# A change to a kernel

A Trainium2 kernel in Tile. Each change is traced through the code before it is run; then its result is given, and at the end why.

## The inputs

The reference program's inputs, by name, type and shape:

~~~text
L0_attn_x: float32 [4, 512, 512]
L0_attn_W_DQ: float32 [128, 512]
L0_attn_W_UQ: float32 [2048, 128]
L0_attn_W_QR: float32 [1024, 128]
L0_attn_W_DKV: float32 [128, 512]
L0_attn_W_UK: float32 [2048, 128]
L0_attn_W_UV: float32 [2048, 128]
L0_attn_W_KR: float32 [64, 512]
L0_attn_W_O: float32 [512, 2048]
L0_ffn_W1: float32 [7, 512, 512]
L0_ffn_Wg: float32 [7, 512, 512]
L0_ffn_W2: float32 [7, 512, 512]
L0_ffn_Ws1: float32 [512, 512]
L0_ffn_Wsg: float32 [512, 512]
L0_ffn_Ws2: float32 [512, 512]
L0_ffn_gate_w: float32 [512, 7]
L0_ffn_gate_b: float32 [7]
L0_ffn_biases: float32 [7]
~~~

## The kernel

This version passes the check below. Parts that the changes do not touch are left out, as marked.

~~~python
import math
from contextlib import ExitStack, nullcontext
import concourse.bass as bass
import concourse.tile as tile
from concourse import mybir
from concourse.bass import ts
from concourse.masks import make_identity, make_upper_triangular
from concourse._compat import with_exitstack
F32 = mybir.dt.float32
BF16 = mybir.dt.bfloat16
I32 = mybir.dt.int32
AF = mybir.ActivationFunctionType
ALU = mybir.AluOpType
AX = mybir.AxisListType
PSUM = bass.MemoryType.PSUM
P = 128
B, S, D = 4, 512, 512
NT = B * S
NTT = NT // P
TPB = S // P
DC = D // P
H, DH, DHR, LAT = 16, 128, 64, 128
NPAIR = H // 2
NE, TOPK, FF = 7, 3, 512
FC = FF // P
NUNIT = (NT * TOPK + NE * (S - 1)) // S
NBLK = NUNIT * TPB
SURE = NT * TOPK // S
GE = 32
LN_EPS = 1e-5
CLIP = 80.0
QK_SCALE = 1.0 / math.sqrt(DH + DHR)
PT_W = [S - kc * P for kc in range(TPB)]
@with_exitstack
# ... lines 35 to 58 left out
):
    nc = tc.nc
    keep = tc.keep_in_program_order
    x_f = x.rearrange("b s d -> (b s) d")
    out_f = out.rearrange("b s d -> (b s) d")
    const = ctx.enter_context(tc.tile_pool(name="const", bufs=1))
    ident = const.tile([P, P], F32, tag="ident", name="ident")
    make_identity(nc, ident)
    tri = const.tile([P, P], F32, tag="tri", name="tri")
    make_upper_triangular(nc, tri, 1.0, diag=True)
    ones = const.tile([P, P], F32, tag="ones", name="ones")
    nc.gpsimd.memset(ones, 1.0)
    one_row = const.tile([P, P], F32, tag="one_row", name="one_row")
    nc.gpsimd.memset(one_row, 0.0)
    for j in range(4):
        nc.gpsimd.memset(one_row[32 * j : 32 * j + 1, :], 1.0)
    acc = const.tile([P, NTT, D], F32, tag="acc", name="acc")
    xnT = const.tile([P, DC, NT], F32, tag="xnT", name="xnT")
    dram = ctx.enter_context(tc.tile_pool(name="dram", bufs=1, space=bass.MemoryType.DRAM))
    xn_d = dram.tile([NT * 4, D // 4], F32, tag="xn_d", name="xn_d")
    y_d = dram.tile([NBLK * P, D], F32, tag="y_d", name="y_d")
    m_d = dram.tile([H // 4, 7, P, D], F32, tag="m_d", name="m_d")
    pos_i = const.tile([P, NTT, TOPK], I32, tag="pos_i", name="pos_i")
    wk = const.tile([P, NTT, TOPK], F32, tag="wk", name="wk")
    idx_i = const.tile([P, 4, NBLK], I32, tag="idx_i", name="idx_i")
    es_i = const.tile([P, NUNIT], I32, tag="es_i", name="es_i")
    used_i = const.tile([P, 1], I32, tag="used_i", name="used_i")
    moe = ctx.enter_context(ExitStack())
    wb = moe.enter_context(tc.tile_pool(name="wb", bufs=1, side="right"))
    sw = moe.enter_context(tc.tile_pool(name="sw", bufs=1, side="right"))
    fps = moe.enter_context(tc.tile_pool(name="fps", bufs=2, space=PSUM))
    wbuf = [wb.tile([P, DC, D], F32, tag=f"w{i}", name=f"w{i}") for i in range(3)]
    wsum = [
        [wb.tile([P, 2, D // 2], F32, tag=f"f{i}_{k}", name=f"f{i}_{k}") for k in range(3)]
        for i in range(3)
    ]
    half = [slice(0, S // 2), slice(S // 2, S)]
    def rows(src):
        return src.rearrange("(c p) f -> p c f", p=P)
    def ffn_in(at, name, w, x_of, between):
        hp = fps.tile([P, S], F32, tag="h", name=f"h_{name}")
        gp = fps.tile([P, S], F32, tag="g", name=f"g_{name}")
        for ps, wt in ((hp, w[0]), (gp, w[1])):
            for f in range(FC):
                for c in range(DC):
                    keep(
                        nc.tensor.matmul(
                            ps[:, ts(f, P)],
                            wt[:, c, ts(f, P)],
                            x_of(c),
# ... lines 109 to 114 left out
        sl = sw.tile([P, S], F32, tag="v", name=f"sl_{name}", bufs=5)
# ... lines 116 to 119 left out
    def ffn_out(name, at_t, w, fix=lambda ins: None):
        yp = fps.tile([P, D], F32, tag="y", name=f"y_{name}")
        for f in range(FC):
            fix(
                nc.tensor.matmul(
                    yp, at_t[:, f, :], w[2][:, f, :], start=(f == 0), stop=(f == FC - 1)
                )
            )
        return yp
    def behind(eng):
        there = reversed(nc.cur_bb.bb.instructions)
        prev = next((i for i in there if i.engine == eng.engine), None)
        return tc.issue_after(prev) if prev is not None else nullcontext()
    def gather(blk, q):
        s, t = divmod(blk, TPB)
        if q == 0:
            xs[blk] = sw.tile([P, 4, P], F32, tag="xs", name=f"xs_{blk}", bufs=4)
        with behind(nc.gpsimd):
            nc.gpsimd.indirect_dma_start(
                out=xs[blk][:, q, :],
                out_offset=None,
                in_=xn_d[:, :],
                in_offset=bass.IndirectOffsetOnAxis(ap=idx_i[:, q, blk : blk + 1], axis=0),
                bounds_check=NT * 4 - 1,
            )
    xs, xT = {}, {}
    def turn(blk):
        s, t = divmod(blk, TPB)
        if t == 0:
            xT[s] = sw.tile([P, DC, S], F32, tag="x", name=f"xT_{s}") if s <= SURE else xT[SURE]
        to = xT[s][:, :, ts(t, P)].rearrange("p c (q i) -> p q c i", q=4)
        keep(nc.vector.transpose(to, xs.pop(blk).rearrange("p q (c j) -> p q c j", c=DC)))
    ORDER = (0, 1, 5, 4, 6, 2, 3)
    BANK = (0, 1, 2, 0, 2, 0, 0)
    def first_factors(add, sub, a11, a12, a21, a22, s1, s2, s4, s3):
        add(s1, a21, a22)
        sub(s2, s1, a11)
        sub(s4, a12, s2)
        sub(s3, a11, a21)
        return a11, a12, s4, a22, s1, s2, s3
    def second_factors(sub, b11, b12, b21, b22, t1, t2, t4, t3):
        sub(t1, b12, b11)
        sub(t2, b22, t1)
        sub(t4, b21, t2)
        sub(t3, b22, b12)
        return b11, b21, b22, t4, t1, t2, t3
    def seven(a, b, banks, then, fix=lambda ins: None):
        used = set()
        for p in ORDER:
# ... lines 169 to 183 left out
    last = [None]
    def load_in(dst, src):
        with tc.issue_after(last[0]) if last[0] is not None else nullcontext():
            last[0] = nc.sync.dma_start(dst, src).ins
    def load_unit(s, i, n):
        with tc.issue_after(last[0]) if last[0] is not None else nullcontext():
            e = nc.sync.value_load(es_i[0:1, s : s + 1], min_val=0, max_val=NE - 1)
            mine = (w1, wg, w2)[i][bass.ds(e, 1), :, :].rearrange("o d f -> (o d) f")
            last[0] = nc.sync.dma_start(wbuf[i][:, :, half[n]], rows(mine)[:, :, half[n]]).ins
    def turn4(dst, src, halves=False):
        for q in range(4):
            for r in range(4):
                to = dst[ts(r, 32), :, ts(q, 32)]
                if halves:
                    to = dst[ts(r, 32), :, ts(q // 2, 64)]
                    to = to.rearrange("f c (r i) -> f c i r", r=2)[:, :, ts(q % 2, 16), :]
                yield lambda to=to, q=q, r=r: keep(
                    nc.vector.transpose(to, src[ts(q, 32), :, ts(r, 32)])
                )
    V, G = nc.vector, nc.gpsimd
    def block(t):
        if len(t.shape) > 2:
            axes = " ".join("abc"[: len(t.shape) - 1])
            t = t.rearrange(f"p {axes} -> p ({axes})")
        return t.rearrange("p (j f) -> p j f", j=2)
    def blocks(t):
        return [[t[:, 2 * k : 2 * k + 2, half[n]] for n in range(2)] for k in range(2)]
    def banks_of(tag, name):
        ps = []
        for k, t in enumerate((tag, tag, "tp")):
            ps.append(block(fps.tile([P, S], F32, tag=t, name=f"{name}_{k}")))
        return ps
    def product(name, tag, a, w, done, hooks):
        banks = banks_of(tag, name)
        def kept(i, k):
            t = sw.tile([P, D], F32, tag="v", name=f"v{i}_{name}", bufs=5)
            keep(nc.scalar.copy(block(t), banks[k]))
            return block(t)
        copies = {0: (1, 0), 5: (2, 0), 4: (5, 2), 6: (3, 0)}
        sums = {1: 1, 2: 2, 3: 0}
        def then(p):
            if p in copies:
                done(copies[p][0], kept(*copies[p]))
            else:
                done(-p, banks[sums[p]])
            if p in hooks:
                hooks[p]()
        seven(a, w, banks, then, keep)
    def product_h(name, at, a, w, hooks={}, fix=lambda ins: None, more=G):
        (c11, c12), (c21, c22) = blocks(at)
        v = {}
        def silu(*blocks):
            for c in blocks:
                keep(nc.scalar.activation(c, c, AF.Silu))
        def done(i, src):
            v[i] = src
            if i == -1:
                fix(V.tensor_add(c11, src, v[1]))
            elif i == 3:
                silu(c11)
                fix(more.tensor_add(c22, v[3], v[5]))
            elif i == -2:
                fix(V.tensor_add(c12, src, v[2]))
            elif i == -3:
                silu(c12, c22)
                keep(nc.scalar.activation(c21, src, AF.Silu))
        product(f"h{name}", "h", a, w, done, hooks)
    def product_g(name, at, a, w, hooks={}, fix=lambda ins: None, more=G):
# ... lines 252 to 267 left out
        x = [block(sw.tile([P, S], F32, tag=f"as{i}", name=f"as{i}_{name}")) for i in (1, 2, 4)]
# ... lines 269 to 273 left out
    def act_tile(name):
        return sw.tile([P, FC, S], F32, tag="at", name=f"at_{name}")
    def feature_factors(i, add, sub):
        (a11, a21), (a12, a22) = blocks(wbuf[i])
        return first_factors(add, sub, a11, a12, a21, a22, *wsum[i], a21)
    def weight_factors(sub):
        (b11, b12), (b21, b22) = blocks(wbuf[2])
        return second_factors(sub, b11, b12, b21, b22, *wsum[2], b12)
    GATHER = (*range(10), *range(15, 21))
    fac, todo = {}, []
    rows_of, x_sums = {}, []
    def later(eng):
        def add(*t):
            todo.append(lambda: keep(eng.tensor_add(*t)))
        def sub(*t):
            todo.append(lambda: keep(eng.tensor_sub(*t)))
        return add, sub
    def do(n):
        for op in todo[:n]:
            op()
        del todo[:n]
    def unit_work(s, k, hi):
# ... lines 296 to 310 left out
        if n < hi:
# ... lines 312 to 319 left out
            if k in (18, 19, 20):
                if k == 18:
                    (b11, b12), (b21, b22) = blocks(xT[n])
                    if n <= SURE:
                        x_sums[:] = [
                            sw.tile([P, S], F32, tag=f"xt{i}", name=f"xt{i}_r{n}") for i in range(3)
# ... lines 326 to 331 left out
    def unit_hooks(s, stage, hi, work):
        def hook(i):
            return lambda: work(s, 7 * stage + i, hi)
        return {p: hook(i) for i, p in enumerate(ORDER)}
    with tc.tile_pool(name="rt", bufs=1) as rt, tc.tile_pool(name="fwork", bufs=2) as fw:
        gw = rt.tile([P, DC, GE], F32, tag="gw", name="gw")
        gb = rt.tile([P, NE], F32, tag="gb", name="gb")
        eb = rt.tile([P, NE], F32, tag="eb", name="eb")
        def load_x(g):
            keep(nc.sync.dma_start(acc[:, g, :], x_f[ts(g, P), :]))
        def center(mv, rs, t):
            return mv[:, t, 0:1], rs[:, t : t + 1], ALU.subtract, ALU.mult
        def norm(g0, n):
            return scaled(g0, n, *statistics(g0, n))
        def statistics(g0, n):
            mv = fw.tile([P, n, 2], F32, tag=f"mv{n}", name=f"mv_{g0}")
            for t in range(n):
                st = fw.tile([P, 6], F32, tag="st", name=f"st_{g0}_{t}")
                keep(nc.vector.bn_stats(st, acc[:, g0 + t, :]))
                keep(nc.vector.bn_aggr(mv[:, t, :], st))
            ve = fw.tile([P, n], F32, tag=f"ve{n}", name=f"ve_{g0}")
            keep(nc.vector.tensor_scalar_add(ve, mv[:, :, 1], LN_EPS))
            sd = fw.tile([P, n], F32, tag=f"sd{n}", name=f"sd_{g0}")
            keep(nc.scalar.activation(sd, ve, AF.Sqrt))
            return mv, ve, sd
        def scaled(g0, n, mv, ve, sd):
            r0 = fw.tile([P, n], F32, tag=f"r0{n}", name=f"r0_{g0}")
            keep(nc.vector.reciprocal(r0, sd))
            nt = fw.tile([P, n], F32, tag=f"nt{n}", name=f"nt_{g0}")
# ... lines 361 to 363 left out
            rs = fw.tile([P, n], F32, tag=f"rs{n}", name=f"rs_{g0}")
            keep(nc.vector.tensor_mul(rs, r0, nt))
            out = []
            for t in range(n):
                g = g0 + t
                if n == 1 or t % 2 == 0:
                    xp = fw.tile([P, 4, DC, 32], F32, tag="xp", name=f"xp_{g}")
                else:
                    xp = sw.tile([P, DC, P], F32, tag="xs", name=f"xp_{g}", bufs=4)
                    xp = xp.rearrange("p a (c j) -> p a c j", c=DC)
                if n == 1:
                    xn = sw.tile([P, D], F32, tag=("as1", "as2", "as4", "xt0")[g], name=f"xn_{g}")
# ... lines 376 to 386 left out
            xq = sw.tile([P, DC, S], F32, tag=tag, name=f"xq_{g0}")
# ... lines 388 to 393 left out
        def turn_batch(b, xq):
            for t in range(TPB):
                to = xnT[:, :, ts(b * TPB + t, P)].rearrange("p c (q i) -> p q c i", q=4)
                src = xq[:, ts(t, 4), :].rearrange("p q (c j) -> p q c j", c=DC)
                keep(nc.vector.transpose(to, src))
        def turn_x(g, xn):
            tp = fps.tile([P, DC, P], F32, tag="tp", name=f"xt_{g}")
            for c in range(DC):
                keep(nc.tensor.transpose(tp[:, c, :], xn[:, ts(c, P)], ident))
            keep(nc.scalar.copy(xnT[:, :, ts(g, P)], tp))
        def expert_of_unit(first, left, unit):
            per = [P, NUNIT, NE]
            cmp = rt.tile(per, F32, tag="cmp", name="cmp")
            es = rt.tile([P, 2, NUNIT], F32, tag="es", name="es")
# ... lines 408 to 415 left out
            full = rt.tile([P, NUNIT], F32, tag="full", name="full")
# ... lines 417 to 430 left out
            any_ = rt.tile([P, 2, NE], F32, tag="any", name="any")
            nc.vector.tensor_scalar(any_[:, 0, :], left, float(P), None, ALU.is_gt)
            nc.vector.tensor_scalar(any_[:, 1, :], left, 0.0, None, ALU.is_gt)
            n_any = rt.tile([P, 2], F32, tag="n_any", name="n_any")
            nc.vector.tensor_reduce(n_any, any_, AX.X, ALU.add)
            nc.vector.tensor_scalar(n_any[:, 1:2], n_any[:, 1:2], -1.0, None, ALU.add)
            most = rt.tile([P, 1], F32, tag="most", name="most")
# ... lines 438 to 440 left out
        def routing():
            lgT_ps = fps.tile([P, S], F32, tag="tp", name="lgT_ps")
# ... lines 443 to 453 left out
            lgT = rt.tile([P, S], F32, tag="lgT", name="lgT")
            nc.vector.tensor_copy(lgT, lgT_ps)
            yield
            lg = fps.tile([P, TPB, P], F32, tag="tp", name="lg")
# ... lines 458 to 460 left out
            def t3(tag, dt=F32):
                return rt.tile(full, dt, tag=tag, name=tag)
            def t2(tag):
                return rt.tile([P, NTT], F32, tag=tag, name=tag)
            def over_e(a):
                return a[:, :, None].to_broadcast(full)
            def over_g(a):
                return a[:, None, :].to_broadcast(full)
# ... lines 469 to 486 left out
            before = rt.tile([P, NTT, NE, NE], F32, tag="before", name="before")
# ... lines 488 to 515 left out
            all_b = rt.tile([P, NE], BF16, tag="all_b", name="all_b")
            nc.vector.tensor_copy(all_b, src[:, NTT - 1, :])
            yield
            ps = fps.tile([P, NTT, NE], F32, tag="tp", name="pos_ps")
            keep(nc.tensor.matmul(ps, below_b, sel_b, start=True, stop=False))
            keep(nc.tensor.matmul(ps, ones_b, exc_b, start=False, stop=True))
            tot = fps.tile([P, NE], F32, tag="g", name="tot_ps")
            keep(nc.tensor.matmul(tot, ones_b, all_b, start=True, stop=True))
            tot_s = rt.tile([P, NE], F32, tag="tot_s", name="tot_s")
            nc.vector.tensor_copy(tot_s, tot)
            big = rt.tile([P, NE, B], F32, tag="big", name="big")
# ... lines 527 to 532 left out
            ns = rt.tile([P, NE], F32, tag="ns", name="ns")
            nc.vector.tensor_reduce(ns, big, AX.X, ALU.add)
            first = rt.tile([P, NE + 1], F32, tag="first", name="first")
# ... lines 536 to 538 left out
            left = rt.tile([P, NE], F32, tag="left", name="left")
            nc.vector.scalar_tensor_tensor(left, ns, -float(S), tot_s, ALU.mult, ALU.add)
            key = rt.tile([P, NE], F32, tag="key", name="key")
            nc.vector.scalar_tensor_tensor(key, left, 8.0, blk_n[:, :NE], ALU.mult, ALU.subtract)
            more = rt.tile([P, NE, NE], F32, tag="more", name="more")
# ... lines 544 to 549 left out
            unit = rt.tile([P, NE], F32, tag="unit", name="unit")
            nc.vector.tensor_reduce(unit, more, AX.X, ALU.add)
            nc.vector.tensor_scalar(unit, unit, first[:, NE : NE + 1], None, ALU.add)
            off = rt.tile([P, 3, NE], F32, tag="off", name="off")
# ... lines 554 to 570 left out
            posk = rt.tile([P, NTT, TOPK], F32, tag="posk", name="posk")
# ... lines 572 to 581 left out
            ri = rt.tile(pick, I32, tag="ri", name="ri")
            si = rt.tile(pick, I32, tag="si", name="si")
            nc.vector.tensor_scalar(ri, pos_i, P - 1, None, ALU.bitwise_and)
            nc.vector.tensor_scalar(si, pos_i, 7, None, ALU.logical_shift_right)
            rf = rt.tile(pick, F32, tag="rf", name="rf")
            sf = rt.tile(pick, F32, tag="sf", name="sf")
# ... lines 588 to 590 left out
            for q in range(4):
                gs = slice(q * TPB, (q + 1) * TPB)
                oh = [P, TPB, TOPK, P]
                ohr = fw.tile(oh, BF16, tag="ohr", name=f"ohr_{q}", bufs=1)
# ... lines 595 to 601 left out
                ohs = fw.tile([P, TPB, TOPK, 2, NBLK], BF16, tag="ohs", name=f"ohs_{q}", bufs=1)
                eq = fw.tile(os_, F32, tag="eq", name=f"eq_{q}", bufs=1)
# ... lines 604 to 617 left out
                if tok is None:
                    tok = fps.tile([P, 2, NBLK], F32, tag="tp", name="tok_ps")
# ... lines 620 to 630 left out
            tg = rt.tile([P, NBLK], F32, tag="tg", name="tg")
# ... lines 632 to 637 left out
            tq = fps.tile([P, 4, NBLK], F32, tag="tp", name="tq")
# ... lines 639 to 643 left out
        def shared_in(g, between):
            at = fw.tile([P, FC, P], F32, tag="at1", name=f"at_s{g}")
            return ffn_in(at, f"s{g}", shared, lambda c: xnT[:, c, ts(g, P)], between)
        def shared_out(g, at, fix=lambda ins: None):
            yp = ffn_out(f"s{g}", at, shared, fix)
            fix(nc.vector.tensor_add(acc[:, g, :], yp, acc[:, g, :]))
        def tokens(b):
            (b11, b12), (b21, b22) = blocks(xnT[:, :, ts(b, S)])
            x, ops = [], []
            def place(i):
                t = sw if i < 3 else fw
                x.append(block(t.tile([P, S], F32, tag=f"xt{i}", name=f"xt{i}_{b}", bufs=1)))
                return x[-1]
            def sub(*t):
                keep(V.tensor_sub(*t))
# ... lines 659 to 668 left out
        def parts_of(b):
            it = tokens(b)
            return lambda: next(it)
        def product_y(b, a, w, hooks={}, fix=lambda ins: None):
            def c(t, n):
                g = b * TPB + 2 * t
                return acc[:, g : g + 2, half[n]]
            to = {1: c(0, 0), -1: c(0, 0), 2: c(0, 1), -2: c(0, 1)}
            to.update({5: c(1, 1), 3: c(1, 1), -3: c(1, 0)})
            def done(i, src):
                eng = G if i > 0 else V
                fix(eng.tensor_add(to[i], src, to[i]))
            product(f"ys{b}", "y", a, w, done, hooks)
        def load(dst, src):
            keep(nc.sync.dma_start(dst, src))
        load_x(0)
# ... lines 685 to 692 left out
        warm = fps.tile([P, TPB, P], F32, tag="y", name="warm")
        for i in range(13):
            keep(nc.tensor.matmul(warm[:, i % TPB, :], ident, ident, start=True, stop=True))
        below_b = rt.tile([P, P], BF16, tag="below_b", name="below_b")
        make_upper_triangular(nc, below_b, 1.0, diag=False)
        ones_b = rt.tile([P, P], BF16, tag="ones_b", name="ones_b")
        nc.gpsimd.memset(ones_b, 1.0)
        row_n = rt.tile([P, P], F32, tag="row_n", name="row_n")
        blk_n = rt.tile([P, NBLK], F32, tag="blk_n", name="blk_n")
        by512 = rt.tile([P, B], F32, tag="by512", name="by512")
        part_n = rt.tile([P, 1], F32, tag="part_n", name="part_n")
        for t, n, step, mul in (
            (row_n, P, 1, 0), (blk_n, NBLK, 1, 0), (by512, B, S, 0), (part_n, 1, 1, 1)
        ):
# ... lines 707 to 710 left out
        quarter_i = rt.tile([P, 1], I32, tag="quarter_i", name="quarter_i")
        quarter_n = rt.tile([P, 1], F32, tag="quarter_n", name="quarter_n")
        row_of = rt.tile([P, 4, 4, 32], F32, tag="row_of", name="row_of")
# ... lines 714 to 717 left out
        none = rt.tile([P, P], F32, tag="none", name="none")
        nc.gpsimd.memset(none, 0.0)
        nc.gpsimd.memset(gw, 0.0)
        tiles = {0: norm(0, 1)}
        turn_x(0, tiles[0])
        tiles[1] = norm(1, 1)
        def between_0():
            tiles[2] = norm(2, 1)
            turn_x(1, tiles[1])
            tiles[3] = norm(3, 1)
            for g in range(2 * TPB, NTT):
                load_x(g)
            load(gw[:, :, :NE], gate_w.rearrange("(c p) e -> p c e", p=P))
            load(gb, gate_b[None, :].to_broadcast([P, NE]))
            load(eb, biases[None, :].to_broadcast([P, NE]))
        def between():
            if t + 1 < TPB:
                turn_x(t + 1, tiles[t + 1])
                xq[t] = norm(t * TPB, TPB)
            else:
                stats[3] = statistics(3 * TPB, TPB)
                turn_batch(1, xq.pop(1))
        stats = {}
        at, xq = None, {}
# ... lines 742 to 747 left out
        def route():
            next(parts)
        def gadd(*t):
            return G.tensor_add(*t)
        def gsub(*t):
            return G.tensor_sub(*t)
# ... lines 754 to 771 left out
        def route_and_sums():
            route()
            x_of()
# ... lines 775 to 777 left out
        at_2 = fw.tile([P, FC, S], F32, tag="at2", name="at_s2", bufs=1)
# ... lines 779 to 789 left out
        def gathers(n):
            for t, q in wanted[:n]:
                gather(t, q)
            del wanted[:n]
        def first_gathers():
            route()
            gathers(2)
        one, two = (lambda n=n: gathers(n) for n in (1, 2))
# ... lines 798 to 807 left out
    aw = ctx.enter_context(tc.tile_pool(name="aw", bufs=1))
    dqT = aw.tile([P, DC, LAT], F32, tag="dqT", name="dqT")
    dkvT = aw.tile([P, DC, LAT], F32, tag="dkvT", name="dkvT")
    krT = aw.tile([P, DC, P], F32, tag="krT", name="krT")
    qrT = aw.tile([P, NPAIR, P], F32, tag="qrT", name="qrT")
    a_h = aw.tile([P, H, LAT], F32, tag="a_h", name="a_h")
    stage = ExitStack()
    sg = stage.enter_context(tc.tile_pool(name="stage", bufs=1))
    def unit_out(s, a, w, hooks):
        def to(t, n):
            at = (s * TPB + 2 * t) * P
            return y_d[at : at + 2 * P, half[n]].rearrange("(j p) f -> p j f", p=P)
        v = {}
        def done(i, src):
# ... lines 822 to 831 left out
            elif i == -3:
                t = block(sw.tile([P, D], F32, tag="v", name=f"v4_r{s}", bufs=5))
# ... lines 834 to 836 left out
    def quarters(name, n=4):
        t = sg.tile([P, DC, n, 32], F32, tag="in", name=f"in_{name}", bufs=2)
        return t, [t[ts(a, 32)] for a in range(4)]
    def nothing():
        pass
    def turn_quarters(dst, t):
        to = dst.rearrange("p c (q i) -> p (c q) i", q=4)
        turned = lambda: keep(nc.vector.transpose(to, t.rearrange("p c q j -> p (c q) j")))
        return [nothing] * 15 + [turned]
    def turn_halves(dst, t):
        steps, n = [], t.shape[2]
        for q in range(4):
            to = dst[:, :, ts(q // 2, 64)].rearrange("f c (r i) -> f c i r", r=2)
            to = to[:, :, ts(q % 2, 16), :]
            steps.append(lambda to=to, q=q: keep(nc.vector.transpose(to, t[:, :, q % n, :])))
        return [nothing] * 12 + steps
    def piece_down(name, src, dst):
        def load():
            n = src.shape[0] // 32
            t, parts = quarters(name, n)
            of = src.rearrange("(q i) (c f) -> i c q f", i=32, c=DC)
            for a, part in enumerate(parts):
                load_in(part, of[:, :, :, ts(a, 32)])
            return t
        def first(t):
            return (turn_quarters if src.shape[0] == P else turn_halves)(dst, t)
        return load, first, None
    def piece_qr(q):
        def load():
            t, parts = quarters(f"qr{q}")
            for a, part in enumerate(parts):
                src = w_qr[q * 4 * P : (q + 1) * 4 * P, ts(a, 32)]
                load_in(
                    part.rearrange("i c q j -> i (c q) j"),
                    src.rearrange("(n i) j -> i n j", i=32),
                )
            return t
        def first(t):
            return turn_halves(qrT[:, ts(q, 4), :], t)
        return load, first, None
    def four(src, q):
        return src[q * 4 * DH : (q + 1) * 4 * DH, :].rearrange("(h p) l -> p h l", p=P)
    def piece_a(q):
        def load():
            t = [sg.tile([P, 4, LAT], F32, tag=f"a{i}", name=f"in_a{q}_{i}") for i in range(2)]
            for i, src in enumerate((w_uq, w_uk)):
                load_in(t[i], four(src, q))
            return t
        def second(t):
            ap = fps.tile([P, 4, LAT], F32, tag="tp", name=f"ap_{q}")
            for k in range(4):
                keep(
                    nc.tensor.matmul(
                        ap[:, k, :], t[0][:, k, :], t[1][:, k, :], start=True, stop=True
                    )
                )
            keep(nc.scalar.copy(a_h[:, ts(q, 4), :], ap))
        return load, None, second
    uv, woT = {}, {}
    def piece_m(h):
        def load():
            if h % 4 == 0:
                uv[h // 4] = sg.tile([P, 4, LAT], F32, tag="uv", name=f"uv_{h // 4}", bufs=2)
                load_in(uv[h // 4], four(w_uv, h // 4))
            t, parts = quarters(f"m{h}")
            for a, part in enumerate(parts):
                src = w_o[:, h * DH + 32 * a : h * DH + 32 * a + 32]
                load_in(
                    part.rearrange("i c q j -> i (c q) j"),
                    src.rearrange("(n i) j -> i n j", i=32),
                )
            return t
        def first(t):
            woT[h] = sg.tile([P, DC, P], F32, tag="woT", name=f"woT_{h}", bufs=2)
            return turn_quarters(woT[h], t)
        def second(t):
            mp = fps.tile([P, D], F32, tag="y", name=f"mp_{h}")
            wo = woT.pop(h).rearrange("p c d -> p (c d)")
            keep(nc.tensor.matmul(mp, uv[h // 4][:, h % 4, :], wo, start=True, stop=True))
            if h % 2 == 0:
                mg[h // 2] = sg.tile([P, 2, D], F32, tag="mg", name=f"mg_{h // 2}", bufs=3)
            keep(nc.scalar.copy(mg[h // 2][:, h % 2, :], mp))
            if h % 4 == 3:
                assert not w_steps
                factors(h // 4, mg.pop(h // 2 - 1), mg.pop(h // 2))
        return load, first, second
    mg = {}
    def factors(q, m0, m1):
        (b11, b12), (b21, b22) = ([m[:, :, half[n]] for n in range(2)] for m in (m0, m1))
        t = [sg.tile([P, 2, D // 2], F32, tag=f"t{k}", name=f"t{k}_{q}") for k in range(3)]
        def sub(*t):
            w_steps.append(lambda: keep(V.tensor_sub(*t)))
        of = second_factors(sub, b11, b12, b21, b22, *t, b12)
        def store():
            for p, f in enumerate(of):
                with behind(nc.gpsimd):
                    nc.gpsimd.dma_start(m_d[q, p].rearrange("l (j f) -> l j f", j=2), f)
        w_steps.append(store)
# ... lines 935 to 941 left out
    STEPS = 9
    loads, firsts, seconds = {}, {}, {}
    done = 0
    for k, (_, first, second) in enumerate(pieces):
# ... lines 946 to 954 left out
    loaded, steps = {}, []
    def lat(b, i):
        return xnT[:, i, ts(b, S)]
    def project(b, psum):
        if b % 2 == 0:
            two = psum(f"pj_kr_{b}")
            for c in range(DC):
                for j in range(2):
                    r = slice(j * DHR, (j + 1) * DHR)
                    keep(
                        nc.tensor.matmul(
                            two[r, :],
                            krT[:, c, r],
                            xnT[:, c, ts(b + j, S)],
                            start=(c == 0),
                            stop=(c == DC - 1),
                        )
                    )
            raw = hw.tile([P, S], F32, tag="raw", name=f"kraw_{b}")
            keep(nc.scalar.copy(raw, two))
            turned[b] = hw.tile([P, S], F32, tag="kr", name=f"kr_{b}", bufs=1)
            rope(turned[b], raw, f"k{b}")
        ps = []
        for wT, name in ((dqT, "cq"), (dkvT, "ckv")):
            p = psum(f"pj_{name}_{b}")
            for c in range(DC):
                keep(
                    nc.tensor.matmul(
                        p, wT[:, c, :], xnT[:, c, ts(b, S)], start=(c == 0), stop=(c == DC - 1)
                    )
                )
            ps.append(p)
        keep(nc.scalar.copy(lat(b, 0), ps[0]))
        keep(nc.vector.tensor_copy(lat(b, 1), ps[1]))
        src = turned[b - b % 2][(b % 2) * DHR : (b % 2 + 1) * DHR, :]
        for j in range(2):
            keep(nc.vector.tensor_copy(lat(b, 2)[j * DHR : (j + 1) * DHR, :], src))
    turned = {}
    def turn_keys(b, psum=None):
        if psum is None:
            dst, src = (lat(b, i).rearrange("p (k f) -> p k f", k=TPB) for i in (3, 1))
            for step in turn4(dst, src):
                step()
            return
        tp = psum(f"ckvt_{b}")
        for k in range(TPB):
            keep(nc.tensor.transpose(tp[:, ts(k, P)], lat(b, 1)[:, ts(k, P)], ident))
        keep(nc.scalar.copy(lat(b, 3), tp))
    def rope(dst, raw, name):
        swap = hw.tile([P, S], F32, tag="swap", name=f"swap_{name}")
        keep(nc.vector.tensor_mul(dst, raw, tables[0]))
        for r in range(4):
            here, there = slice(32 * r, 32 * r + 32), slice(32 * (r ^ 1), 32 * (r ^ 1) + 32)
            keep(nc.vector.tensor_mul(swap[there, :], raw[here, :], tables[1][here, :]))
        keep(nc.gpsimd.tensor_sub(dst, dst, swap))
    pairs = [(b, hp) for b in range(B) for hp in range(NPAIR)]
    n = len(pairs)
    qs, pts, sus, outs = {}, {}, {}, {}
    def rotary_query(i, ps):
        b, hp = pairs[i]
        keep(nc.tensor.matmul(ps, qrT[:, hp, :], lat(b, 0), start=True, stop=True))
        raw = hw.tile([P, S], F32, tag="raw", name=f"qraw_{i}")
        qr = hw.tile([P, S], F32, tag="qr", name=f"qr_{i}", bufs=1)
        qs[i] = [qr]
        def copy():
            keep(nc.scalar.copy(raw, ps))
        def turn():
            rope(qr, raw, f"q{i}")
        return copy, turn
    def query(i, j, ps):
        b, hp = pairs[i]
        keep(nc.tensor.matmul(ps, a_h[:, 2 * hp + j, :], lat(b, 0), start=True, stop=True))
        qc = hw.tile([P, S], F32, tag=f"qc{j}", name=f"qc_{i}_{j}", bufs=1)
        qs[i].append(qc)
        def copy():
            keep(nc.scalar.copy(qc, ps))
        return copy
    def first_queries():
        copy, turn = rotary_query(0, fps.tile([P, S], F32, tag="tp", name="pq_r"))
        copy()
        turn()
        for j in range(2):
            query(0, j, fps.tile([P, S], F32, tag="y", name=f"pq_{j}"))()
    late = 4 + (done - 1) // STEPS
    def psum_moe():
        tags = iter("y y tp".split())
        def psum(name):
            return fps.tile([P, S], F32, tag=next(tags), name=name)
        return psum
    def attention_work(s):
        nonlocal hw
        if s == late:
            stage.close()
            hw = ctx.enter_context(tc.tile_pool(name="hw", bufs=2))
            for name, src in (("cosT", rope_c), ("sinT", rope_s)):
                tables.append(hw.tile([P, S], F32, tag=name, name=name, bufs=1))
# ... lines 1051 to 1059 left out
    def attention_steps(s):
        for k in loads.get(s, []):
            loaded[k] = pieces[k][0]()
        for k in firsts.get(s, []):
            steps.extend(pieces[k][1](loaded[k]))
        if s == late + 2:
            dst, src = (lat(0, i).rearrange("p (k f) -> p k f", k=TPB) for i in (3, 1))
            steps.extend(turn4(dst, src))
    QUARTER = {0: 0, 4: 1, 7: 2, 10: 3}
    POPS = (3, 2, 2, 2, 3, 3, 3, 3, 3, 3, 2, 1, 0, 0, 0, 0, 2, 2, 0, 0, 2)
    def work(s, k, hi):
        unit_work(s, k, hi)
        if k in QUARTER:
            attention_steps(4 * s + QUARTER[k])
        if k - 1 in QUARTER:
            attention_work(4 * s + QUARTER[k - 1])
        for step in steps[: POPS[k]]:
            step()
        del steps[: POPS[k]]
        for step in w_steps[:1]:
            step()
        del w_steps[:1]
    def run(lo, hi, known, work):
        for s in range(lo, hi):
            at = act_tile(f"r{s}")
            product_h(f"r{s}", at, fac["h"], fac["x"], unit_hooks(s, 0, known, work), keep, V)
            a = product_g(f"r{s}", at, fac["g"], fac["x"], unit_hooks(s, 1, known, work), keep, V)
            unit_out(s, a, fac["y"], unit_hooks(s, 2, known, work))
    hw, tables = None, []
# ... lines 1089 to 1091 left out
    with tc.If(used < SURE + 1) as few:
        at = act_tile("few").rearrange("p c (t f) -> p t c f", t=TPB)[:, 0]
        at = ffn_in(at, "few", wbuf, lambda c: xT[SURE][:, c, :P], nothing)
        y = sw.tile([P, D], F32, tag="v", name="y_few", bufs=5)
        keep(nc.scalar.copy(y, ffn_out("few", at, wbuf, keep)))
        nc.sync.dma_start(y_d[ts(SURE * TPB, P), :], y)
    with few.Else():
# ... lines 1099 to 1107 left out
    ap = ctx.enter_context(tc.tile_pool(name="ap", bufs=2))
    mw = ctx.enter_context(tc.tile_pool(name="mw", bufs=1))
    ps_s = ctx.enter_context(tc.tile_pool(name="ps_s", bufs=1, space=PSUM))
    ps_p = ctx.enter_context(tc.tile_pool(name="ps_p", bufs=3, space=PSUM))
    def psum(name):
        return ps_p.tile([P, S], F32, tag="pj", name=name)
    PT = {(0, 0): 0, (1, 0): S, (0, 2): 2 * S, (1, 2): 2 * S + 2 * P}
    PT.update({(0, 1): 3 * S, (0, 3): 3 * S + 3 * P, (1, 1): 4 * S, (1, 3): 4 * S + 3 * P})
    def scores(i):
        b = pairs[i][0]
        qr, *qc = qs.pop(i)
        bank = {}
        for j in range(2):
            bank[j, 0] = ps_s.tile([P, S], F32, tag=f"a{j}", name=f"sa_{i}_{j}")
            bank[j, 1] = bank[j, 3] = ps_s.tile([P, S], F32, tag=f"b{j}", name=f"sb_{i}_{j}")
        bank[0, 2] = ps_s.tile([P, S], F32, tag="c", name=f"sc_{i}")
        bank[1, 2] = psum(f"sd_{i}")
        def where(j, kc):
            o = 3 * P if kc == 3 else 0
            return bank[j, kc][:, o : o + PT_W[kc]]
        order = [(j, kc) for kc in (0, 2, 1, 3) for j in range(2)]
        for j, kc in order:
            keep(
                nc.tensor.matmul(
                    where(j, kc),
                    lat(b, 1)[:, ts(kc, P)],
                    qc[j][:, kc * P :],
                    start=(kc != 3),
                    stop=False,
                )
            )
        for j, kc in order:
            r = slice(j * DHR, (j + 1) * DHR)
            keep(
                nc.tensor.matmul(
                    where(j, kc),
                    lat(b, 2)[r, ts(kc, P)],
                    qr[r, kc * P :],
                    start=False,
                    stop=(kc != 1),
                )
            )
        return bank
    def weights(i, bank, then, behind):
        pt = ap.tile([P, 5 * S], F32, tag="pt", name=f"pt_{i}")
        def clip(to, src):
            keep(nc.vector.tensor_scalar(to, src, CLIP, -CLIP, ALU.min, ALU.max))
        def exp(t):
            keep(nc.scalar.activation(t, t, AF.Exp, scale=QK_SCALE))
        def mask(t, at, k=1, step=P):
            m = t[:, at : at + P]
            keep(nc.gpsimd.tensor_mul(m, m, tri))
        for j in range(2):
            a = pt[:, ts(j, S)]
            clip(a, bank[j, 0])
            exp(a)
            mask(pt, PT[j, 0])
        half = 2 * P
        for j in (1, 0):
            clip(pt[:, PT[j, 2] : PT[j, 2] + half], bank[j, 2][:, :half])
        exp(pt[:, ts(2, S)])
        for j in range(2):
            mask(pt, PT[j, 2])
        then()
        for j in range(2):
            t = pt[:, ts(3 + j, S)]
            clip(t, bank[j, 1])
            exp(t)
            mask(pt, PT[j, 1])
            mask(pt, PT[j, 3])
        behind()
        su = []
        for j in range(2):
            t = ap.tile([P, S], F32, tag="su", name=f"su_{i}_{j}", bufs=4)
            keep(nc.gpsimd.tensor_copy(t[:, :P], pt[:, PT[j, 0] : PT[j, 0] + P]))
            for kc in range(1, TPB):
                prev = pt[:, PT[j, 0] + P : PT[j, 0] + S] if kc == 1 else t[:, kc * P :]
                keep(
                    nc.gpsimd.tensor_add(
                        t[:, kc * P :], prev, pt[:, PT[j, kc] : PT[j, kc] + PT_W[kc]]
                    )
                )
            su.append(t)
        pts[i], sus[i] = pt, su
    og = {}
    def values(i, j):
        b, q = pairs[i][0], i // 2
        pt = pts[i]
        av = psum(f"av_{i}_{j}")
        for kc in range(TPB):
            keep(
                nc.tensor.matmul(
                    av[:, kc * P :],
                    lat(b, 3)[:, ts(kc, P)],
                    pt[:, PT[j, kc] : PT[j, kc] + PT_W[kc]],
                    start=(kc == 0),
                    stop=(kc == TPB - 1),
                )
            )
        if q not in og:
            og[q] = ap.tile([P, 4, S], F32, tag="og", name=f"og_{q}")
        keep(nc.scalar.copy(og[q][:, 2 * (i % 2) + j, :], av))
    def bank(tag):
        return lambda name: ps_s.tile([P, S], F32, tag=tag, name=name)
    def sums(q):
        sb = bank("a0")(f"sb_{q}")
        for j, su in enumerate(sus.pop(2 * q) + sus.pop(2 * q + 1)):
            keep(nc.tensor.matmul(sb[ts(j, 32), :], ones[:, :32], su, start=True, stop=True))
        rc = ap.tile([P, S], F32, tag="rc", name=f"rc_{q}", bufs=1)
        keep(nc.vector.reciprocal(rc, sb))
        return rc
    spread = {}
    def spread_by_dma(q, rc):
        spread[q] = []
        for j in range(4):
            rb = ap.tile([P, S], F32, tag="rb", name=f"rb_{q}_{j}", bufs=4)
            for m in range(4):
                nc.sync.dma_start(rb[ts(m, 32), :], rc[ts(j, 32), :])
            spread[q].append(rb)
    def spread_by_matmul(q, rc):
        spread[q] = []
        for j, ps in enumerate((bank("a1"), psum, psum, psum)):
            rb = ps(f"rb_{q}_{j}")
            r = ts(j, 32)
            keep(nc.tensor.matmul(rb, one_row[r, :], rc[r, :], start=True, stop=True))
            spread[q].append(rb)
    firsts_of = {}
    def divide(q):
        o = og.pop(q)
        for j, rb in enumerate(spread.pop(q)):
            keep(nc.vector.tensor_mul(o[:, j, :], o[:, j, :], rb))
        a11, a21 = (o[:, 0:2, half[t]] for t in range(2))
        a12, a22 = (o[:, 2:4, half[t]] for t in range(2))
        x = [ap.tile([P, 2, S // 2], F32, tag=f"s{k}", name=f"s{k}_{q}") for k in (1, 2, 4)]
        def add(*t):
            keep(nc.vector.tensor_add(*t))
        def sub(*t):
            keep(nc.vector.tensor_sub(*t))
        firsts_of[q] = first_factors(add, sub, a11, a12, a21, a22, *x, a21)
    def load_factors(q):
        w = []
        for p in range(7):
            w.append(mw.tile([P, 2, D // 2], F32, tag=f"m{p}", name=f"m{p}_{q}"))
        for p in ORDER:
            src = m_d[q % (H // 4), p].rearrange("l (j f) -> l j f", j=2)
            keep(nc.sync.dma_start(w[p], src))
        return w
    def project_out(q, between=None, first_added=None):
# ... lines 1256 to 1259 left out
        def c(t, n):
            g = b * TPB + 2 * t
            return acc[:, g : g + 2, half[n]]
        def kept(name, k):
            v = ap.tile([P, 2, S // 2], F32, tag=name, name=f"{name}_{q}", bufs=1)
            keep(nc.scalar.copy(v, banks[k]))
            return v
        def add(block, v):
            keep(nc.gpsimd.tensor_add(block, block, v))
        def add_bank(block, k):
            keep(nc.vector.tensor_add(block, banks[k], block))
        def store(t, cols):
            if hp == NPAIR - 2:
                g = b * TPB + 2 * t
                to = out_f[g * P : (g + 2) * P, cols].rearrange("(t p) f -> p t f", p=P)
                nc.sync.dma_start(to, acc[:, g : g + 2, cols])
        v = {}
        def then(p):
            if p == 0:
                v[1] = kept("v1", 0)
            elif p == 1:
                add_bank(c(0, 0), 1)
                add(c(0, 0), v[1])
                if first_added is not None:
                    first_added()
            elif p == 5:
                v[2] = kept("v2", 0)
                add(c(0, 1), v[2])
            elif p == 4:
                v[5] = kept("v5", 2)
                add(c(1, 1), v[5])
                if between is not None:
                    between()
            elif p == 6:
                v[3] = kept("v3", 0)
                add(c(1, 1), v[3])
                store(1, half[1])
            elif p == 2:
                add_bank(c(0, 1), 2)
                store(0, slice(0, D))
            elif p == 3:
                add_bank(c(1, 0), 0)
                store(1, half[0])
# ... lines 1303 to 1306 left out
    def fetch(g):
        picks[g] = []
        for k in range(TOPK):
            yg = ap.tile([P, D], F32, tag=f"yg{k}", name=f"yg_{g}_{k}", bufs=1)
# ... lines 1311 to 1318 left out
            )
            picks[g].append(yg)
    def combine(g):
        for k, yg in enumerate(picks.pop(g)):
            keep(
                nc.vector.scalar_tensor_tensor(
                    acc[:, g, :], yg, wk[:, g, k : k + 1], acc[:, g, :], ALU.mult, ALU.add
                )
            )
    factors_of = {0: load_factors(0)}
    for i in range(n):
        more = i + 1 < n
        even = i % 2 == 0
        q = i // 2 - 1
        held = scores(i)
        raw_copy, turn_q = rotary_query(i + 1, psum(f"pqr_{i + 1}")) if more else (nothing, nothing)
        qc_copy = query(i + 1, 0, psum(f"pq_{i + 1}_0")) if more else nothing
        weights(i, held, raw_copy, nothing if even else turn_q)
        qc_copy()
        if even and i > 0:
            spread_by_dma(q, sums(q))
        if even:
            turn_q()
        if i > 0:
            values(i - 1, 0)
        if more:
            query(i + 1, 1, psum(f"pq_{i + 1}_1"))()
        if i < 2:
            project(2 + i, psum)
        if 1 < i < 5:
            turn_keys((2, 3, 1)[i - 2], psum)
        if i > 0:
            values(i - 1, 1)
        if even and i > 2:
            project_out(q - 1, first_added=lambda: combine(q))
        if i == 1:
            combine(0)
        if even and i != 2 or i == 1:
            fetch((i + 1) // 2)
        if not even and i > 1:
            divide(q)
    q = n // 2 - 1
    def last_heads():
        combine(NTT - 1)
        values(n - 1, 0)
        values(n - 1, 1)
        last_rc.append(sums(q))
    last_rc = []
    project_out(q - 1, last_heads)
# ... lines 1368 to 1370 left out
_INS = [
# ... lines 1372 to 1375 left out
def _rope_tables():
    import numpy as np
    i = np.arange(0, DHR, 2, dtype=np.float32)
    inv_freq = np.float32(10000.0) ** (-i / np.float32(DHR))
    ang = inv_freq[:, None] * np.arange(S, dtype=np.float32)[None, :]
    cos, sin = np.cos(ang, dtype=np.float32), np.sin(ang, dtype=np.float32)
    c = np.concatenate([cos, cos, cos, cos], axis=0)
    s = np.concatenate([-sin, sin, -sin, sin], axis=0)
    return np.ascontiguousarray(c), np.ascontiguousarray(s)
def kernel(**inputs):
# ... lines 1386 to 1394 left out
    for name, a in given:
        arrays[f"in_{name}_dram"] = a
        args.append(
            nc.dram_tensor(
# ... lines 1399 to 1401 left out
    args.append(
        nc.dram_tensor("out_0_dram", (B, S, D), _mybir.dt.float32, kind="ExternalOutput").ap()
# ... lines 1404 to 1409 left out
~~~

## The check

Each version is built for the chip and then run in the instruction-level simulator with its race detector on. The run must end, and the outputs must be finite and agree with the reference within bounds. A version can fail by a data race, a semaphore race, a deadlock, NaN or inf, wrong values, a read of memory that it has not written, or a refusal by the build. The simulator fills memory that was never written with NaN and refuses most reads of bytes that still belong to an earlier tile. Tile gives a tile its slot at its first write; tiles of one tag take their slots in the order in which the code first writes them, while other ready work may be reordered; a deadlock over slots is found when the kernel is built.

## Change 1, to the kernel above

~~~diff
--- before.py
+++ after.py
@@ -31,6 +31,7 @@
 CLIP = 80.0
 QK_SCALE = 1.0 / math.sqrt(DH + DHR)
 PT_W = [S - kc * P for kc in range(TPB)]
+HP = P // 2
 @with_exitstack
 def kernel_body(
     ctx: ExitStack,
@@ -80,7 +81,6 @@
     m_d = dram.tile([H // 4, 7, P, D], F32, tag="m_d", name="m_d")
     pos_i = const.tile([P, NTT, TOPK], I32, tag="pos_i", name="pos_i")
     wk = const.tile([P, NTT, TOPK], F32, tag="wk", name="wk")
-    idx_i = const.tile([P, 4, NBLK], I32, tag="idx_i", name="idx_i")
     es_i = const.tile([P, NUNIT], I32, tag="es_i", name="es_i")
     used_i = const.tile([P, 1], I32, tag="used_i", name="used_i")
     moe = ctx.enter_context(ExitStack())
@@ -92,6 +92,7 @@
         [wb.tile([P, 2, D // 2], F32, tag=f"f{i}_{k}", name=f"f{i}_{k}") for k in range(3)]
         for i in range(3)
     ]
+    idx_i = wb.tile([P, 4, NBLK], I32, tag="idx_i", name="idx_i")
     half = [slice(0, S // 2), slice(S // 2, S)]
     def rows(src):
         return src.rearrange("(c p) f -> p c f", p=P)
@@ -987,9 +988,22 @@
         keep(nc.scalar.copy(lat(b, 0), ps[0]))
         keep(nc.vector.tensor_copy(lat(b, 1), ps[1]))
         src = turned[b - b % 2][(b % 2) * DHR : (b % 2 + 1) * DHR, :]
-        for j in range(2):
-            keep(nc.vector.tensor_copy(lat(b, 2)[j * DHR : (j + 1) * DHR, :], src))
+        keep(nc.vector.tensor_copy(lat(b, 2)[:DHR, :], src))
+        for h in range(2):
+            to, of = (halves(t, k) for t, k in ((lat(b, 2)[DHR:, :], h), (src, 1 - h)))
+            keep(nc.vector.tensor_copy(to, of))
     turned = {}
+    def halves(t, h):
+        return t.rearrange("p (k h f) -> p k h f", k=TPB, h=2)[:, :, h]
+    def second_head(b):
+        both = [hw.tile([P, S], F32, tag=t, name=f"{t}_{b}") for t in ("ckv_s", "ckvt_s")]
+        for h in range(2):
+            keep(nc.scalar.copy(halves(both[0], h), halves(lat(b, 1), 1 - h)))
+            keep(nc.vector.tensor_copy(both[1][ts(h, HP), :], lat(b, 3)[ts(1 - h, HP), :]))
+        swapped[b] = both
+    swapped = {}
+    def keys(b, j):
+        return swapped[b] if j else (lat(b, 1), lat(b, 3))
     def turn_keys(b, psum=None):
         if psum is None:
             dst, src = (lat(b, i).rearrange("p (k f) -> p k f", k=TPB) for i in (3, 1))
@@ -1065,6 +1079,7 @@
         if s == late + 2:
             dst, src = (lat(0, i).rearrange("p (k f) -> p k f", k=TPB) for i in (3, 1))
             steps.extend(turn4(dst, src))
+            steps.append(lambda: second_head(0))
     QUARTER = {0: 0, 4: 1, 7: 2, 10: 3}
     POPS = (3, 2, 2, 2, 3, 3, 3, 3, 3, 3, 2, 1, 0, 0, 0, 0, 2, 2, 0, 0, 2)
     def work(s, k, hi):
@@ -1108,6 +1123,9 @@
     ap = ctx.enter_context(tc.tile_pool(name="ap", bufs=2))
     mw = ctx.enter_context(tc.tile_pool(name="mw", bufs=1))
     ps_s = ctx.enter_context(tc.tile_pool(name="ps_s", bufs=1, space=PSUM))
+    tris = [tri, mw.tile([P, P], F32, tag="tri_s", name="tri_s")]
+    for j in range(2):
+        keep(nc.gpsimd.tensor_copy(tris[1][ts(j, HP), :], tri[ts(1 - j, HP), :]))
     ps_p = ctx.enter_context(tc.tile_pool(name="ps_p", bufs=3, space=PSUM))
     def psum(name):
         return ps_p.tile([P, S], F32, tag="pj", name=name)
@@ -1130,7 +1148,7 @@
             keep(
                 nc.tensor.matmul(
                     where(j, kc),
-                    lat(b, 1)[:, ts(kc, P)],
+                    keys(b, j)[0][:, ts(kc, P)],
                     qc[j][:, kc * P :],
                     start=(kc != 3),
                     stop=False,
@@ -1154,27 +1172,27 @@
             keep(nc.vector.tensor_scalar(to, src, CLIP, -CLIP, ALU.min, ALU.max))
         def exp(t):
             keep(nc.scalar.activation(t, t, AF.Exp, scale=QK_SCALE))
-        def mask(t, at, k=1, step=P):
-            m = t[:, at : at + P]
-            keep(nc.gpsimd.tensor_mul(m, m, tri))
+        def mask(j, kc):
+            m = pt[:, PT[j, kc] : PT[j, kc] + P]
+            keep(nc.gpsimd.tensor_mul(m, m, tris[j]))
         for j in range(2):
             a = pt[:, ts(j, S)]
             clip(a, bank[j, 0])
             exp(a)
-            mask(pt, PT[j, 0])
+            mask(j, 0)
         half = 2 * P
         for j in (1, 0):
             clip(pt[:, PT[j, 2] : PT[j, 2] + half], bank[j, 2][:, :half])
         exp(pt[:, ts(2, S)])
         for j in range(2):
-            mask(pt, PT[j, 2])
+            mask(j, 2)
         then()
         for j in range(2):
             t = pt[:, ts(3 + j, S)]
             clip(t, bank[j, 1])
             exp(t)
-            mask(pt, PT[j, 1])
-            mask(pt, PT[j, 3])
+            mask(j, 1)
+            mask(j, 3)
         behind()
         su = []
         for j in range(2):
@@ -1190,18 +1208,36 @@
             su.append(t)
         pts[i], sus[i] = pt, su
     og = {}
+    av_of = {}
+    def values_edge(i):
+        b, pt = pairs[i][0], pts[i]
+        av = av_of[i] = [psum(f"av_{i}_{j}") for j in range(2)]
+        for kc in range(TPB):
+            for j in range(2):
+                r, at = ts(j, HP), PT[j, kc]
+                keep(
+                    nc.tensor.matmul(
+                        av[j][:, kc * P : kc * P + HP],
+                        keys(b, j)[1][r, ts(kc, P)],
+                        pt[r, at : at + HP],
+                        start=(kc == 0),
+                        stop=False,
+                        skip_group_check=True,
+                    )
+                )
     def values(i, j):
         b, q = pairs[i][0], i // 2
-        pt = pts[i]
-        av = psum(f"av_{i}_{j}")
+        pt, av = pts[i], av_of[i][j]
         for kc in range(TPB):
+            at = PT[j, kc]
             keep(
                 nc.tensor.matmul(
-                    av[:, kc * P :],
-                    lat(b, 3)[:, ts(kc, P)],
-                    pt[:, PT[j, kc] : PT[j, kc] + PT_W[kc]],
-                    start=(kc == 0),
+                    av[:, kc * P + HP :],
+                    keys(b, j)[1][:, ts(kc, P)],
+                    pt[:, at + HP : at + PT_W[kc]],
+                    start=False,
                     stop=(kc == TPB - 1),
+                    skip_group_check=True,
                 )
             )
         if q not in og:
@@ -1331,7 +1367,10 @@
         even = i % 2 == 0
         q = i // 2 - 1
         held = scores(i)
-        raw_copy, turn_q = rotary_query(i + 1, psum(f"pqr_{i + 1}")) if more else (nothing, nothing)
+        if i > 0:
+            values_edge(i - 1)
+        free = bank("a1")
+        raw_copy, turn_q = rotary_query(i + 1, free(f"pqr_{i + 1}")) if more else (nothing, nothing)
         qc_copy = query(i + 1, 0, psum(f"pq_{i + 1}_0")) if more else nothing
         weights(i, held, raw_copy, nothing if even else turn_q)
         qc_copy()
@@ -1342,11 +1381,13 @@
         if i > 0:
             values(i - 1, 0)
         if more:
-            query(i + 1, 1, psum(f"pq_{i + 1}_1"))()
+            query(i + 1, 1, free(f"pq_{i + 1}_1"))()
         if i < 2:
             project(2 + i, psum)
         if 1 < i < 5:
             turn_keys((2, 3, 1)[i - 2], psum)
+        if i % NPAIR == 5 and i // NPAIR + 1 < B:
+            second_head(i // NPAIR + 1)
         if i > 0:
             values(i - 1, 1)
         if even and i > 2:
@@ -1360,6 +1401,7 @@
     q = n // 2 - 1
     def last_heads():
         combine(NTT - 1)
+        values_edge(n - 1)
         values(n - 1, 0)
         values(n - 1, 1)
         last_rc.append(sums(q))
~~~

### Trace

1. The diff in order.
 - Adds `HP` = 64.
 - Moves `idx_i` from pool `const` to pool `wb`.
 - `project` writes the upper half of `lat(b, 2)` with the two 64-key halves of each chunk exchanged.
 - Adds `halves`, `second_head` (`hw` tags `ckv_s`, `ckvt_s`), `swapped` and `keys`.
 - Appends `second_head(0)` to `steps`.
 - Adds `tri_s` in `mw`, filled by two GpSimd copies.
 - `scores` takes `keys(b, j)[0]`, and `mask` takes `tris[j]`.
 - Adds `values_edge`, with K=64 matmuls into two `pj` banks. `values` then continues with `start=False`.
 - The main loop calls `values_edge(i - 1)` after `scores(i)`. `pqr` and `pq_1` move to bank `a1`, and `second_head` runs at i = 5, 13, 21.
 - `last_heads` gains `values_edge(n - 1)`.

2. `idx_i`: the printed reader is `gather`, which belongs to the expert phase and its `sw` tiles. The later `fetch` is partly left out; its printed companion data are `pos_i` and `wk`. `wb` is entered on `moe`, and nothing printed reads `idx_i` after the `ap` pool opens. No early release appears.

3. Does the attention phase still fit? Bytes per partition:
 - `const`: four 512 tiles, 32768 + 32768, 192 + 192, 96, 32 = 68096.
 - `aw`: 2048·3 + 4096 + 8192 = 18432.
 - `hw`: raw 4096, kr 2048, swap 4096, qr 2048, qc0 and qc1 4096, tables 4096, plus new 8192 = 28672.
 - `ap`: pt 20480, su 8192, og 16384, rc 2048, rb 8192, s1/s2/s4 12288, v 8192, yg 6144 = 81920.
 - `mw`: 14336 + 512 = 14848.

 The sum is 211968. The Trainium skill gives 224 − 16, about 208 KiB, so about 900 bytes remain. With `idx_i` (1152) still in `const` it would have overflowed, so the move is what makes room. Before `moe` closes, `hw` (28672) replaces `stage`, whose printed tiles are 4096 + 4096 + 4096 + 4096 + 12288 + 6144 = 34816, so that phase does not grow.

4. Is the key exchange consistent for head 1? `both[0]` half h is `lat(b,1)` half 1−h in each chunk. The upper rows of `lat(b,2)` get the same exchange, so both score matmuls for j=1 put key 64 of a chunk on partition 0 and key 0 on partition 64. `tris[1]` rows 0–63 come from `tri` rows 64–127 and the reverse, matching. `both[1]` rows are exchanged the same way from `lat(b,3)`, whose partitions are keys. `sums` adds over all partitions, so order is irrelevant there. For odd b, `src` starts at partition 64 and the lower copy shifts to 0, the kind of shift the old loop made on VectorE too. All values agree.

5. Coverage in the edge scheme. For chunk kc, queries kc·128..+63 see only the first 64 keys of that chunk. These lie on rows 0–63 for j=0 and 64–127 for j=1, exactly `ts(j, HP)`. `values` for kc covers columns kc·128+64 to 511: 448, 320, 192 and 64 columns, matching `PT_W[kc] - HP`. Query 130 gets chunk 0 from `values` kc=0 and chunk 1 from the edge. Query 200 gets chunks 0 and 1 in full. The dropped products were masked zeros.

6. Do the written bits give the right sums? Edge kc=0 uses `start=True`, which clears the bank on all four quadrants (M = 128), then sets columns 0–63. Edge kc=1,2,3 find clear bits and overwrite 128–191, 256–319, 384–447. `values` kc=0 overwrites 64–127, 192–255, 320–383, 448–511 and adds on the edge columns. kc=1,2,3 add. No second `start` hits those banks while they are live, since each holds one tile.

7. Row tiles: could two of them meet in one bank? Within the edge, av0 is written only from rows 0–63 and av1 only from 64–127, in separate banks. The later full-height matmul into av0 uses every row group, so it is not a disjoint row tile running beside the edge. In the loop the query matmuls also stand between. In `last_heads` they do not, but matmuls start and complete in program order per the Trainium skill.

8. The `pj` slots (3) in iteration i, mid trip i=10: `sd_10`, `av_9_0`, `av_9_1`; then `pq_11_0` needs the slot of `sd_10`, freed by the clip in `weights(10)`. That clip depends only on scores already issued on TensorE, so no cycle exists. Bank `a1`: `sa_10_1` is freed by a clip, `pqr_11` by `raw_copy`, and `pq_11_1` by its immediate copy, before `sa_11_1`. Each holder's reader waits on no later TensorE work.

9. Trip i=1: `pq_2_0` is copied and `av_0_0` is copied by `values(0, 0)`. Then `project(3)` takes `pj_cq_3` and `pj_ckv_3` while `av_0_1` is held until `values(0, 1)`. Three are live, which fits with slots drawn from a free pool; a strict ring would place `pj_ckv_3` on `av_0_1`. Allocation takes from free slots at first write, so this fits with none to spare. Trips 2–4 hold only `ckvt` and `av_{i-1}_1`.

10. `last_heads` runs at p == 4 inside `project_out`, with that function's banks 0 and 2 still in use: bank 0 is written again later and bank 2 is read at p == 2. The old form needed one `pj` slot at a time; now two are needed together. The bank choice is in left-out lines of `project_out`. It stalls only if two of the open ones are `pj`; the printed lines do not show that. `sums` taking `a0` there shows only that `a0` is not held.

11. `second_head` order: for b=0 it follows the 16 `turn4` steps and runs after `hw` exists, as late+2 > late. `POPS` gives 9 steps per quarter, so 17 steps still need two quarters, as 16 did. For b=1, i=5 follows `turn_keys(1)` at i=4 and precedes `scores(8)`. For b=2, i=13 reuses the slot of b=0, last read by `values(7, 1)` at i=8. For b=3, i=21 does the same after i=16. Nothing is read unwritten.

12. Operands: the GpSimd copies touch SBUF only. ScalarE and VectorE copies have one SBUF input each. The lhsT and rhs of the edge matmul start on the same partition (0 or 64). The changed `tri_s` is written in full before `mask(1, ...)`, ordered by Tile.

13. Weighing: arithmetic, bits, space and lifetimes close. The riskiest new access is the pair of `pj` banks opened together by `values_edge`, above all at i=1 and in `last_heads`. The first is closed by the `qc_copy()` and `values(i - 1, 0)` releases; the second rests on unseen bank tags. A pass is forecast, with a slot deadlock as the main alternative.

Verdict before the run: it passes the check (chance of passing: 77 in 100).

### Result

The version passed the check. It also gave the right result on a Trainium2 chip.

## Why change 1 passed

A near version failed with a data race:

~~~text
PsumBankConflict: PSUM bank conflict (core 0): PE WRITE(av_0_1_7117) and the earlier PE WRITE(av_0_1_7117) both use PSUM bank 7, partitions 0-31, and nothing orders them: the earlier instruction is PE instruction #1709 and engine PE is only synchronized with PE instructions through #1689. PSUM collision: two Tensor Engine matmuls from different row tiles (stationary operands at SBUF partitions 64 and 0, tiling mode 64x128) write the same PSUM bank quadrant (partitions 0-127 and 0-127) without ordering. The PE array runs different row tiles of one tiling mode concurrently; on trn2 this is NRT error 1004 (PSUM_COLLISION) at 4 or more fp32 columns per matmul and silently wrong sums at 1-2 colum [cut]
~~~

From that version to this one (the hunks that bear on the fault; 7 others are left out):

~~~diff
--- before.py
+++ after.py
@@ -987,14 +987,22 @@
             ps.append(p)
         keep(nc.scalar.copy(lat(b, 0), ps[0]))
-        keys_in_order(lat(b, 1), ps[1])
+        keep(nc.vector.tensor_copy(lat(b, 1), ps[1]))
         src = turned[b - b % 2][(b % 2) * DHR : (b % 2 + 1) * DHR, :]
-        for j in range(2):
-            keys_in_order(lat(b, 2)[j * DHR : (j + 1) * DHR, :], src)
-    def keys_in_order(dst, src):
-        dst, src = (t.rearrange("p (k o h f) -> p k o h f", k=2, o=2, h=2) for t in (dst, src))
-        keep(nc.vector.tensor_copy(dst[:, :, 0], src[:, :, 0]))
+        keep(nc.vector.tensor_copy(lat(b, 2)[:DHR, :], src))
         for h in range(2):
-            keep(nc.vector.tensor_copy(dst[:, :, 1, h], src[:, :, 1, 1 - h]))
+            to, of = (halves(t, k) for t, k in ((lat(b, 2)[DHR:, :], h), (src, 1 - h)))
+            keep(nc.vector.tensor_copy(to, of))
     turned = {}
+    def halves(t, h):
+        return t.rearrange("p (k h f) -> p k h f", k=TPB, h=2)[:, :, h]
+    def second_head(b):
+        both = [hw.tile([P, S], F32, tag=t, name=f"{t}_{b}") for t in ("ckv_s", "ckvt_s")]
+        for h in range(2):
+            keep(nc.scalar.copy(halves(both[0], h), halves(lat(b, 1), 1 - h)))
+            keep(nc.vector.tensor_copy(both[1][ts(h, HP), :], lat(b, 3)[ts(1 - h, HP), :]))
+        swapped[b] = both
+    swapped = {}
+    def keys(b, j):
+        return swapped[b] if j else (lat(b, 1), lat(b, 3))
     def turn_keys(b, psum=None):
         if psum is None:
@@ -1202,24 +1211,19 @@
     av_of = {}
     def values_edge(i):
-        b = pairs[i][0]
-        pt = pts[i]
+        b, pt = pairs[i][0], pts[i]
         av = av_of[i] = [psum(f"av_{i}_{j}") for j in range(2)]
-        begun = set()
-        for flip in range(2):
-            for k in range(0, TPB, 2):
-                for odd in range(2):
-                    j, kc, r = odd ^ flip, k + odd, ts(odd, HP)
-                    at = PT[j, kc]
-                    keep(
-                        nc.tensor.matmul(
-                            av[j][:, kc * P : kc * P + HP],
-                            lat(b, 3)[r, ts(kc, P)],
-                            pt[r, at : at + HP],
-                            start=(j not in begun),
-                            stop=False,
-                            skip_group_check=True,
-                        )
+        for kc in range(TPB):
+            for j in range(2):
+                r, at = ts(j, HP), PT[j, kc]
+                keep(
+                    nc.tensor.matmul(
+                        av[j][:, kc * P : kc * P + HP],
+                        keys(b, j)[1][r, ts(kc, P)],
+                        pt[r, at : at + HP],
+                        start=(kc == 0),
+                        stop=False,
+                        skip_group_check=True,
                     )
-                    begun.add(j)
+                )
     def values(i, j):
         b, q = pairs[i][0], i // 2
@@ -1230,5 +1234,5 @@
                 nc.tensor.matmul(
                     av[:, kc * P + HP :],
-                    lat(b, 3)[:, ts(kc, P)],
+                    keys(b, j)[1][:, ts(kc, P)],
                     pt[:, at + HP : at + PT_W[kc]],
                     start=False,
~~~

The easiest place to break is `values_edge`, whose K=64 matmuls run from two row tiles and accumulate into banks. The deciding rule is in the message and, as the Trainium skill's PSUM page also says, two row tiles may not write one bank at the same time. The line that keeps it is `r, at = ts(j, HP), PT[j, kc]`: the rows depend on `j` alone, as does the bank `av[j]`. So `av[0]` is written only from partitions 0-63 and `av[1]` only from 64-127.

The near version used `j, kc, r = odd ^ flip, k + odd, ts(odd, HP)`. With `flip` 0, `av[1]` is written from rows 64-127, and with `flip` 1 from rows 0-63. The message names that pair on `av_0_1`: stationary operands at 64 and 0, tiling mode 64x128, nothing ordering them.

Fixing the rows per head needs head 1's keys in swapped halves. `second_head`, the swapped upper rows of `lat(b, 2)` and `tris[1]` supply this for scores, values and mask alike. The full-height matmuls of `values` write the same banks later in another tiling mode; the message speaks of row tiles of one mode. Space also holds: 211968 of about 212,800 bytes, which 1152 more for `idx_i` in `const` would exceed.

The trace in hindsight. The forecast was right. Step 7 decided it: each `av` bank has one row tile within the edge. Steps 4 to 6 close the values, and the 211968 bytes of step 3 recount correctly.

Step 7 is false in "In the loop the query matmuls also stand between": at i = 31 `more` is False and `even` is False, so `values(30, 0)` follows `values_edge(30)` directly. Its appeal to program order does not by itself clear row tiles, which the near run shows.

The pass settles the doubts of steps 9 and 10: three live `pj` tiles at i = 1 and two in `last_heads` build without deadlock. Step 10 rested on left-out lines of `project_out`, and step 2 partly on those of `fetch`.

To carry over. When matmuls with K of 64 are split over row tiles and accumulate in PSUM, list for each bank the start partition of every operand pair that writes it. Within one tiling mode, each bank quadrant should see one row tile only, unless a wait or an explicit drain separates them.
